# A change to a kernel

A Trainium2 kernel in raw Bass. Each change is traced through the code before it is run; then its result is given, and at the end why.

## The inputs

The reference program's inputs, by name, type and shape:

~~~text
x: float32 [64, 64, 1024]
cond_512: float32 [64, 128]
L0_cond_weights: float32 [4, 64, 64, 3]
L0_cond_biases: float32 [4, 64]
L0_cond_mod_w: float32 [4, 64, 128]
L0_cond_mod_b: float32 [4, 64]
L1_cond_weights: float32 [4, 64, 64, 3]
L1_cond_biases: float32 [4, 64]
L1_cond_mod_w: float32 [4, 64, 128]
L1_cond_mod_b: float32 [4, 64]
L2_cond_weights: float32 [4, 64, 64, 3]
L2_cond_biases: float32 [4, 64]
L2_cond_mod_w: float32 [4, 64, 128]
L2_cond_mod_b: float32 [4, 64]
L3_cond_weights: float32 [4, 64, 64, 3]
L3_cond_biases: float32 [4, 64]
L3_cond_mod_w: float32 [4, 64, 128]
L3_cond_mod_b: float32 [4, 64]
~~~

## The kernel

This version passes the check below. Parts that the changes do not touch are left out, as marked.

~~~python
from contextlib import ExitStack
import numpy as np
import concourse.bass as bass
from concourse import mybir
F32 = mybir.dt.float32
F32R = mybir.dt.float32r
ALU = mybir.AluOpType
ACT = mybir.ActivationFunctionType
IDENT = ACT.Identity
NB, C, L, SD = 64, 64, 1024, 128
NBLK, NLAY, K = 4, 4, 3
NL = NBLK * NLAY
# ... lines 13 to 17 left out
GS = 8
NG = NB // GS
NR = 3
QS = 4
STEPS = [(p % NG, p // NG) for p in range(NG * NBLK)]
NS = len(STEPS)
NN = NS * GS
NQ = NN // QS
V_LEAD, G_LEAD = 7, 4
V_LATE, G_LATE = {0: -3, 2: 1}, {1: 0}
NW = 2
FIRST_EDGES, EDGE_SLOT, EDGE_STEPS = 16, 4, (0, 3, 5, 7)
GATHER, APPLY = 1, 2
# ... lines 31 to 44 stand in the diff
NY, NO, NS_ = 8, 3, 8
YT, OT, ST = 0, NY * C, (NY + NO) * C
NSET = NS_ * C
HEAD = NB + 2 * NL + C
SMALL = HEAD + 7 * K + (8 + 3) * K
LT = {2: 0, 0: 1, 3: 2}
NJ = 7
RJ = slice(1, 6)
HJ, H_LAST, H_EXTRA = slice(2, 7), 1, slice(0, 8, 7)
ALLBLUR = [1, 6, 15, 20, 15, 6, 1]
ZP, OP, VG, EP = 0, 2, 4, 6
# ... lines 56 to 61 left out
def blur_table():
    t = np.zeros((2 * C, NJ * K), np.float32)
    for half in range(2):
        for j in range(NJ):
# ... lines 66 to 85 left out
def build(nc, x, ends, pack, taps, w3in, small, sets, out):
    ctx = ExitStack()
    with ctx:
        def sb(name, shape, dt=F32):
            return ctx.enter_context(nc.sbuf_tensor(name, shape, dt))
        def sem(name):
            return ctx.enter_context(nc.semaphore(name))
        ps = ctx.enter_context(nc.psum_tensor("ps", [128, 8, 512], F32))
# ... lines 94 to 97 left out
        w0h = sb("w0h", [128, NW, 4, C], F32R)
        w0l = sb("w0l", [128, NW, 4, C], F32R)
        w2h = sb("w2h", [128, NW, 4, C], F32R)
        w2l = sb("w2l", [128, NW, 4, C], F32R)
        w2d = sb("w2d", [128, NW, 4, C], F32R)
        rh = sb("rh", [128, NW, NJ + 1, C], F32R)
        rl = sb("rl", [128, NW, NJ + 1, C], F32R)
        w2dl = sb("w2dl", [128, NW, 4, C], F32R)
        rd = sb("rd", [128, NW, NJ, C], F32R)
        rdl = sb("rdl", [128, NW, NJ, C], F32R)
        names = ["S0", "T1", "bz", "bx", "E1", "E2", "D3", "ub", "sbb", "c3"]
        tab = {n: sb(f"t_{n}", [128, NBLK, NB]) for n in names}
# ... lines 110 to 115 left out
        w3q = sb("w3q", [128, 2, QS, C])
        w3h = sb("w3h", [128, 2, QS, C], F32R)
        w3l = sb("w3l", [128, QS, C], F32R)
        vf = sb("vf", [128, 3, QS, C])
        vh = sb("vh", [128, 5, QS, C], F32R)
        vl = sb("vl", [128, 3, QS, C], F32R)
        gp = sb("gp", [128, QS, 4, C])
        gh = [sb(f"gh{i}", [128, QS // 2, 8, C], F32R) for i in range(3)]
        gl = [sb(f"gl{i}", [128, QS // 2, 8, C], F32R) for i in range(3)]
# ... lines 125 to 134 left out
        LC = NLAY * C
        scr = sb("scr", [128, LC * (K + 6) + 2 * NJ * C + 8 * C])
        def xcols(lo, n):
            return scr[:, lo:lo + n]
        wsq = xcols(0, LC * K)[0:C].rearrange("p (l t c) -> p l t c", l=NLAY, t=K)
        wsum = wsq[:, :, 0, :]
# ... lines 141 to 143 left out
        rf = [xcols(LC * (K + 6) + i * NJ * C, NJ * C).rearrange("p (j c) -> p j c", j=NJ) for i in range(2)]
        etmp = xcols(LC * (K + 6) + 2 * NJ * C, 8 * C).rearrange("p (j c) -> p j c", j=8)
# ... lines 146 to 148 left out
        coef = misc[:, HEAD:HEAD + 7 * K]
# ... lines 150 to 152 left out
        w2f = pk[:, :, OFF_W2:OFF_WT].rearrange("p k (j c) -> p k j c", j=4)
        wT2 = pk[:, :, OFF_WT:OFF_W1N].rearrange("p k (l t c) -> p k l t c", l=3, t=K)
        wT = wT2[0:C]
        w1n = pk[:, :, OFF_W1N:OFF_W0].rearrange("p k (t c) -> p k t c", t=K)
        w0f = pk[:, :, OFF_W0:WALL].rearrange("p k (j c) -> p k j c", j=4)
        yt = pk[:, :, YT:YT + NY * C].rearrange("p k (j c) -> p k j c", j=NY)
        ot = pk[:, :, OT:OT + NO * C].rearrange("p k (j c) -> p k j c", j=NO)
# ... lines 160 to 173 stand in the diff
        s_pack = [sem(f"s_pack{k}") for k in range(NBLK)]
        s_taps = [sem(f"s_taps{k}") for k in range(NBLK)]
        s_sets = [sem(f"s_sets{k}") for k in range(NBLK)]
        NP = NR * GS // 2
        s_in = [sem(f"s_in{i}") for i in range(NP)]
        s_out = [sem(f"s_out{i}") for i in range(NP)]
        def where(n):
# ... lines 181 to 187 left out
        def v_at(n):
            if n in V_LATE or n in V_LATE.values():
                return (V_LATE[n] + V_LEAD) // QS if n in V_LATE else None
            q, i = divmod(n + V_LEAD, QS)
            return q if i == 0 and 0 <= q < NQ else None
        def g_at(n):
            if n in G_LATE or n in G_LATE.values():
                return (G_LATE[n] + G_LEAD) // QS if n in G_LATE else None
            q, i = divmod(n + G_LEAD, QS)
            return q if i == 0 and 0 <= q < NQ else None
# ... lines 198 to 216 left out
        def loads_at(n):
            last = (NBLK - 1) * NB + NR * GS
            for m in (n + 10, n + 13):
                if m % GS == 0 and NR * GS <= m < NN and (m >= last) == (m == n + 10):
                    return range(m, m + GS, 2)
            return ()
        def setup_at(n):
            k, i = n // NB + 1, n % NB
            if k == NBLK - 1 and i == LAST_BIAS_S:
                return k, (BIAS_S,)
            return (k, (SECOND_SLOTS if k == 1 else SETUP_SLOTS).get(i, ())) if k < NBLK else (None, ())
# ... lines 228 to 231 left out
        def build_at(n):
            k, i = n // NB, n % NB
            at = [(0, BUILD_FIRST[n])] if n in BUILD_FIRST else []
            return at + ([(k + 1, BUILD[i])] if i in BUILD and k + 1 < NBLK else [])
        def sets_at(n):
# ... lines 237 to 239 left out
            return k + 1 if i == max(BUILD) + 1 and k + 1 < NBLK else None
        block = ctx.enter_context(nc.Block())
        @block.sync
        def _(sp):
            def load(n):
                p, use = pair_of(n)
                st, k, b, sl = where(n)
                if use > 1:
                    sp.wait_ge(s_out[p], 32 * (use - 1))
                    if where(n - NR * GS)[1] < NBLK - 1:
                        sp.wait_ge(s["xr"], st - NR + 1)
                if k >= 1:
                    q, made = pair_of(n - NB)
                    sp.wait_ge(s_out[q], 32 * made)
                src = out if k else x
                sp.dma_start(X[:, sl:sl + 2, :], src[b:b + 2].rearrange("b p m -> p b m")).then_inc(s_in[p], 16)
            def store(n):
                p, use = pair_of(n)
                st, k, b, sl = where(n)
                if k < NBLK - 1:
                    sp.wait_ge(s["xnew"], n + 1)
                else:
                    sp.wait_ge(s["oed"], b + 1)
                if n == NN - 1:
                    sp.wait_ge(s["xlast"], 1)
                    sp.dma_start(out[b, :, 0:M // 2], X[:, sl, 0:M // 2]).then_inc(s["olast"], 16)
                    sp.wait_ge(s["xlast"], 2)
                    sp.dma_start(out[b, :, M // 2:XW], X[:, sl, M // 2:XW]).then_inc(s_out[p], 16)
                else:
                    sp.dma_start(out[b], X[:, sl, :]).then_inc(s_out[p], 16)
            sp.dma_start(misc[:, 0:HEAD], small[:, 0:HEAD]).then_inc(s["c_small"], 16)
            sp.dma_start(misc[:, HEAD:SMALL], small[:, HEAD:SMALL]).then_inc(s["coef"], 16)
            sp.dma_start(pk[:, 0, OFF_W2:OFF_WT], pack[0, :, OFF_W2:OFF_WT]).then_inc(s["w2f"], 16)
            sp.dma_start(pk[0:C, 0, OFF_WT + K * C:OFF_W1N], taps[0, 0:C, K * C:OFF_W1N - OFF_WT]).then_inc(s["wa"], 16)
            sp.dma_start(w3f[:, 0, :, :].rearrange("p j c -> p (j c)"), w3in[:, 0:2 * C]).then_inc(s["w3in"], 16)
            sp.dma_start(pk[:, 0, OFF_W0:WALL], taps[0, :, OFF_W0 - PACK:]).then_inc(s["w0f"], 16)
            load(0)
            load(2)
            sp.wait_ge(s["rhi"], 1)
            for h in range(2):
                sp.dma_start(rd[h * C:(h + 1) * C, 0, RJ].bitcast(F32), rh[0:C, 0, HJ].bitcast(F32)).then_inc(s["rdd"], 16)
# ... lines 281 to 289 stand in the diff
            for n in range(6, 2 * GS, 2):
                load(n)
            sp.dma_start(w3f[:, 1:, :, :].rearrange("p k j c -> p (k j c)"), w3in[:, 2 * C:]).then_inc(s["w3rest"], 16)
            for n in range(2 * GS, NR * GS, 2):
                load(n)
            for k in range(1, NBLK):
                sp.dma_start(pk[:, k, 0:PACK], pack[k]).then_inc(s_pack[k], 16)
                sp.dma_start(pk[:, k, PACK:WALL], taps[k]).then_inc(s_taps[k], 16)
                if k == 1:
                    sp.dma_start(xe[:, :, :], ends).then_inc(s["xend"], 16)
            for n in range(NN + 4):
                if n < NN and sets_at(n) is not None:
                    k = sets_at(n)
                    sp.wait_ge(s["eto"], k + 1)
                    sp.dma_start(pk[:, k, ST:ST + NSET], sets[k]).then_inc(s_sets[k], 16)
# ... lines 305 to 310 left out
            for n in range(NN - NR * GS, NN, 2):
                p, use = pair_of(n)
                sp.wait_ge(s_out[p], 32 * use)
            sp.wait_ge(s["olast"], 16)
        @block.tensor
        def _(pe):
            fl = ps[:, EP:EP + 2, :].rearrange("p k n -> p (k n)")
            def twice(at, n, a, b, first=True, last=True):
                for h in range(2):
                    m = pe.matmul(fl[h * C:(h + 1) * C, at:at + n], a, b, start=first, stop=last, skip_group_check=True)
                return m
            def setup(k, stage):
# ... lines 323 to 336 left out
                elif stage == BIAS_U:
# ... lines 338 to 372 left out
            pe.wait_ge(s["wsq"], 1)
# ... lines 374 to 378 left out
            def conv0(n):
# ... lines 380 to 386 left out
                if n % NB == 0:
                    pe.wait_ge(s["w0l"], k + 1)
# ... lines 389 to 394 left out
            def convg(n):
# ... lines 396 to 398 left out
                if n == NN - 1:
                    pe.wait_ge(s["zlo"], n + 1)
                    pe.wait_ge(s["xnew"], n - 1)
                    for part, name in ((0, "cglast"), (M // 2, "convg")):
                        for j, d in enumerate((1, 0, -1, -2)):
                            c, to = slice(ZPAD + d + part, ZPAD + d + part + M // 2), ps[:, EP if part else OP + b, part:part + M // 2]
                            add(to, h[:, 2 * j:2 * j + 2, :], zh[b][:, c], first=(j == 0))
                            add(to, h[:, 2 * j:2 * j + 2, :], zl[b][:, c])
                            m = add(to, l[:, 2 * j:2 * j + 2, :], zh[b][:, c], last=(j == 3))
# ... lines 408 to 410 left out
                if n == 0:
                    pe.wait_ge(s["ghs0"], 2)
                elif i % 2 == 0 or n == 1:
                    pe.wait_ge(s["ghs"], 2 * q + 1 + i // 2)
# ... lines 415 to 419 left out
                if n == 0:
                    pe.wait_ge(s["gl0"], 1)
                elif i % 2 == 0 or n == 1:
                    pe.wait_ge(s["gl"], 2 * q + 1 + i // 2)
                for j, c in taps_at:
                    m = add(o, l[:, j:j + 2, :], zh[b][:, c], last=(j == 6))
                m.then_inc(s["convg"], 1)
            def v_products(q):
                k = STEPS[q * QS // GS][1]
                wh, wl, wd, wdl = w2h[:, k % NW], w2l[:, k % NW], w2d[:, k % NW], w2dl[:, k % NW]
                a = ps[:, VG, :].rearrange("p (o s c) -> p o s c", o=2, s=QS)
                b = ps[:, VG + 1, 0:QS * C].rearrange("p (s c) -> p s c", s=QS)
                left, right = slice(0, 2), slice(2, 4)
                pe.wait_ge(s["w2l"], k + 1)
                if q >= 1:
                    pe.wait_ge(s["gp"], q)
                pe.wait_ge(s["w3h"], q + 1)
                add(a[:, 0], wh[:, left, :], w3h[:, 0], first=True)
                add(a[:, 0], wl[:, left, :], w3h[:, 0])
                add(a[:, 1], wh[:, right, :], w3h[:, 0])
                add(a[:, 1], wl[:, right, :], w3h[:, 0])
                pe.wait_ge(s["w3l"], q + 1)
                add(a[:, 0], wh[:, left, :], w3l[:, :, :])
                add(a[:, 1], wh[:, right, :], w3l[:, :, :])
                pe.wait_ge(s["wl"], k + 1)
                add(a[:, 1], wd[:, left, :], w3h[:, 1])
                add(a[:, 1], wdl[:, left, :], w3h[:, 1], last=True)
                add(b, wd[:, right, :], w3h[:, 1], first=True)
                add(b, wdl[:, right, :], w3h[:, 1], last=True).then_inc(s["V"], 1)
            def g_products(q):
                k = STEPS[q * QS // GS][1]
                h, l, d, dl = rh[:, k % NW], rl[:, k % NW], rd[:, k % NW], rdl[:, k % NW]
                outer, fifth, inner, split = (ps[:, VG + i // 2, i % 2 * QS * C:(i % 2 + 1) * QS * C] for i in range(4))
                pairs = ((inner, 4, 0), (inner, 3, 1), (fifth, 5, 1))
                alone = ((inner, 1, 4), (fifth, 3, 4), (split, 0, 3))
                pe.wait_ge(s["rl"], k + 1)
                pe.wait_ge(s["vh"], q + 1)
# ... lines 457 to 479 stand in the diff
                    return pe.matmul(out_ap, w, a, start=first, stop=last, skip_group_check=True)
                def at(bank, slot, n=1, rows=slice(0, 128)):
                    return ps[rows, bank, slot * NB:(slot + n) * NB]
                top, low = slice(0, C), slice(C, 128)
                if stage == 0:
                    pe.wait_ge(s["xg"], k + 1)
                    pe.wait_ge(s["bv2"], k + 1)
                    for d in range(2):
                        m = mm(at(EP, 0, 3), w0f[:, k, 2 * d:2 * d + 2, :], xe[:, 3 * d:3 * d + 3, :], d == 0, d == 1)
                    m.then_inc(s["zE"], 1)
                elif stage == 1:
# ... lines 491 to 494 left out
                    for to, slot, of, first, last in ((Y_R2, 2, Z_R1, True, False), (Y_R2, 6, Z_R2, False, True),
                                                      (Y_R1, 4, Z_R1, True, True), (Y_OUT, 0, Z_L, True, True)):
                        mm(at(EP + 1, to, 1, top), yt[:, k, slot, :], ze[:, of, :], first, last)
                        mm(at(EP + 1, to, 1, low), yt[:, k, slot + 1, :], ze[:, of, :], first, last)
                    mm(at(EP + 1, Y_RX, 1, top), yt[:, k, 6, :], ze[:, Z_R1, :], True, True)
                    mm(at(EP + 1, Y_RX, 1, low), yt[:, k, 1, :], ze[:, Z_R1, :], True, False)
                    mm(at(EP + 1, Y_IN, 1, top), yt[:, k, 2, :], ze[:, Z_L, :], True, True)
                    mm(at(EP + 1, Y_RX, 1, low), yt[:, k, 5, :], ze[:, Z_R2, :], False, True).then_inc(s["yE"], 1)
# ... lines 503 to 512 left out
                else:
                    pe.wait_ge(s["se"], k + 1)
                    pe.wait_ge(s["eto"], k + 1)
                    mm(at(EP + 1, LEFT, 1, top), ot[:, k, 0, :], se[:, S_L, :], True, True)
                    mm(at(EP + 1, LEFT, 1, low), ot[:, k, 0, :], se[:, S_OUT, :], True, False)
                    mm(at(EP + 1, RIGHT, 1, top), ot[:, k, 0, :], se[:, S_R2, :], True, False)
                    mm(at(EP + 1, LEFT, 1, low), ot[:, k, 1, :], se[:, S_L, :], False, True)
                    mm(at(EP + 1, RIGHT, 1, top), ot[:, k, 1, :], se[:, S_R1, :], False, True)
                    mm(at(EP + 1, RIGHT, 1, low), ot[:, k, 2, :], se[:, S_R, :], True, True).then_inc(s["oE"], 1)
# ... lines 522 to 525 left out
            pe.wait_ge(s["z0"], 1)
            for n in range(NN):
# ... lines 528 to 534 left out
                if n == FIRST_BIAS_U:
                    setup(0, BIAS_U)
                if g_at(n) is not None and n not in G_LATE:
                    g_products(g_at(n))
# ... lines 539 to 549 left out
                if n in G_LATE:
                    g_products(g_at(n))
# ... lines 552 to 554 left out
        def _(act):
            act.dma_start(pk[0:C, 0, OFF_WT:OFF_WT + K * C], taps[0, 0:C, 0:K * C]).then_inc(s["wa2"], 16)
            act.dma_start(pk[:, 0, OFF_W1T:OFF_W2], pack[0, :, OFF_W1T:OFF_W2]).then_inc(s["w1t"], 16)
            act.dma_start(pk[:, 0, 0:OFF_W1T], pack[0, :, 0:OFF_W1T]).then_inc(s_pack[0], 16)
            def squares(k):
                act.activation(wsq[:, 0:3], wT[:, k], ACT.Square)
                act.activation(wsq[:, 3], w1T[0:C, k], ACT.Square).then_inc(s["wsq"], 1)
            def w2hi(k):
                if k >= NW:
                    act.wait_ge(s["V"], (k - NW + 1) * NB // QS)
                act.activation(w2h[:, k % NW], w2f[:, k], ACT.Copy)
                for h in range(2):
                    ins = act.activation(w2d[h * C:(h + 1) * C, k % NW], w2f[0:C, k], ACT.Copy)
                ins.then_inc(s["w2hi"], 1)
            def w0hi(k):
                if k >= NW:
                    act.wait_ge(s["conv0"], (k - NW + 1) * NB)
                act.activation(w0h[:, k % NW], w0f[:, k], ACT.Copy).then_inc(s["w0hi"], 1)
            def rhi(k):
                act.wait_ge(s["rf"], k + 1)
# ... lines 575 to 583 stand in the diff
            def w2lows():
                act.wait_ge(s["w2l"], 1)
                for h in range(2):
                    ins = act.activation(w2dl[h * C:(h + 1) * C, 0], w2l[0:C, 0].bitcast(F32), ACT.Copy)
                ins.then_inc(s["wl"], 1)
            def root(l, count):
                act.wait_ge(s["rcp"], count)
                act.activation(dall[:, l, :], tmp[:, l, :], ACT.Sqrt).then_inc(s["sqrt"], 1)
            def setup(k, stage):
                if stage == SQUARES:
# ... lines 594 to 597 left out
                    w2hi(k)
                    w0hi(k)
                elif stage == RECIP:
                    root(slice(0, NLAY), k + NPART)
                elif stage == SPLIT_W:
                    rhi(k)
                    rdouble(k)
            def xhi(n):
                st, k, b, sl = where(n)
                act.wait_ge(s["S0"], k + 1)
# ... lines 608 to 614 left out
                act.activation(xh[n % 3][:, 0:XW], X[:, sl, :], ACT.Copy, scale=tab["S0"][:, k, b:b + 1]) \
                    .then_inc(s["xhi"], 1)
            def zhi(n):
# ... lines 618 to 625 left out
                act.activation(zh[n % 2][:, ZPAD:ZPAD + M], ps[:, ZP + n % 2, :], IDENT,
                               bias=tab["bx"][:, k, b:b + 1]).then_inc(s["zhi"], 1)
# ... lines 628 to 632 left out
            def w3hi(q):
                act.wait_ge(s["w3q"], q + 1)
                if q >= 1:
                    act.wait_ge(s["V"], q)
                act.activation(w3h[:, :, :, :], w3q[:, :, :, :], ACT.Copy).then_inc(s["w3h"], 1)
            def vhi(q):
                act.wait_ge(s["vf"], q + 1)
# ... lines 640 to 648 stand in the diff
            def ghi(h):
                act.wait_ge(s["gp"], h // 2 + 1)
                if h >= 3:
                    act.wait_ge(s["convg"], 2 * (h - 2))
                src, dst = gp[:, 2 * (h % 2):2 * (h % 2) + 2, :, :], gh[h % 3]
# ... lines 654 to 659 stand in the diff
                act.activation(dst[:, 0:8:2, :], src, ACT.Copy).then_inc(s["gh" + of], 1)
                odd = act.activation(dst[C:128, 1:8:2, :], src[0:C], ACT.Copy)
                if i:
                    odd = act.activation(dst[0:C, 1:6:2, :], src[C:128, 1:4, :], ACT.Copy)
                odd.then_inc(s["ghs" + of], 1)
            act.wait_ge(s["warm"], 1)
            act.activation(warm[:, :], warm[:, :], ACT.Sqrt)
            act.wait_ge(s["wa2"], 16)
            act.activation(wsq[:, LT[2]], wT[:, 0, LT[2]], ACT.Square).then_inc(s["wsq2"], 1)
            act.wait_ge(s["c_small"], 16)
            act.wait_ge(s["Sp2"], 1)
            act.activation(ssq[:, 2, :], ps[0:C, EP, 2 * NB:3 * NB], ACT.Square, bias=vec[0:C, 2:3]).then_inc(s["sq2"], 1)
            act.wait_ge(s["wa"], 16)
            act.activation(wsq[:, 1:3], wT[:, 0, 1:3], ACT.Square)
            act.wait_ge(s["w1t"], 16)
            act.activation(wsq[:, 3], w1T[0:C, 0], ACT.Square).then_inc(s["wsq"], 1)
            act.wait_ge(s["w2f"], 16)
            act.activation(w2h[:, 0], w2f[:, 0], ACT.Copy).then_inc(s["w2hi"], 1)
# ... lines 678 to 681 left out
            act.activation(tab["S0"][:, 0, :], sall[:, 0, :], ACT.Copy).then_inc(s["S0"], 1)
            for h in range(2):
                act.activation(w2d[h * C:(h + 1) * C, 0], w2f[0:C, 0], ACT.Copy)
            w3hi(0)
            w2lows()
            act.wait_ge(s["Dp01"], 1)
            act.wait_ge(s["Dp"], 1)
            for layers in (PARTS[1], PARTS[2]):
                act.activation(var[:, layers, :], ps[:, EP + 1, layers.start * NB:layers.stop * NB]
                               .rearrange("p (l b) -> p l b", b=NB), IDENT, bias=eps[:, 0:1], scale=SCALE * SCALE) \
                    .then_inc(s["var0"], 1)
            act.wait_ge(s["w0f"], 16)
# ... lines 694 to 710 stand in the diff
            zhi(2)
            vends(1)
            xhi(3)
            xhi(4)
            w3hi(2)
            for n in range(2, NN):
                if n > 2 and v_at(n - 2) is not None:
                    vends(v_at(n - 2))
                if n + 3 < NN:
                    xhi(n + 3)
                if n + 1 < NN:
                    zhi(n + 1)
                for half in range(2):
                    if n - 1 - half >= 0 and g_at(n - 1 - half) is not None:
                        ghi(2 * g_at(n - 1 - half) + half)
# ... lines 726 to 735 left out
        def _(dve):
            chain, scaled = [0], [0]
# ... lines 738 to 743 left out
            fl = ps[:, EP:EP + 2, :].rearrange("p k n -> p (k n)")
# ... lines 745 to 748 left out
            def styles(k):
                dve.tensor_copy(tab["S0"][:, k, :], sall[:, 0, :]).then_inc(s["S0"], 1)
# ... lines 751 to 756 left out
            def setup(k, stage):
                T = {n: t[:, k, :] for n, t in tab.items()}
# ... lines 759 to 761 left out
                if stage == SQUARES:
                    dve.wait_ge(s["wsq"], k + 1)
                    link(dve.tensor_tensor(wsum, wsq[:, :, 0, :], wsq[:, :, 1, :], ALU.add))
                    dve.tensor_tensor(wsum, wsum, wsq[:, :, 2, :], ALU.add).then_inc(s["ws"], 1)
# ... lines 766 to 782 left out
                    dve.tensor_tensor(T["T1"], dall[:, 0, :], dall[:, 1, :], ALU.mult)
# ... lines 784 to 790 left out
                elif stage in (R_TAP0, R_TAP1, R_TAP2):
# ... lines 792 to 797 left out
                    elif t == 2:
                        dve.tensor_tensor(rf[0][:, RJ], rf[0][:, RJ], rf[1][:, RJ], ALU.add).then_inc(s["rf"], 1)
                elif stage == SPLIT_W:
                    dve.wait_ge(s["w2hi"], k + 1)
                    dve.wait_ge(s["w0hi"], k + 1)
                    dve.tensor_tensor(w0l[:, k % NW], w0f[:, k], w0h[:, k % NW].bitcast(F32), ALU.subtract).then_inc(s["w0l"], 1)
                    dve.tensor_tensor(w2l[:, k % NW], w2f[:, k], w2h[:, k % NW].bitcast(F32), ALU.subtract).then_inc(s["w2l"], 1)
                    for h in range(2):
                        ins = dve.tensor_tensor(w2dl[h * C:(h + 1) * C, k % NW], w2f[0:C, k], w2h[0:C, k % NW].bitcast(F32), ALU.subtract)
                    ins.then_inc(s["wl"], 1)
                elif stage == SPLIT_R:
                    dve.wait_ge(s["rhi"], k + 1)
                    dve.tensor_tensor(rl[:, k % NW, HJ], rf[0][:, RJ], rh[:, k % NW, HJ].bitcast(F32), ALU.subtract).then_inc(s["rl"], 1)
                    dve.tensor_tensor(rl[:, k % NW, H_EXTRA], rf[0][:, 1:3], rh[:, k % NW, H_EXTRA].bitcast(F32), ALU.subtract)
                    dve.tensor_tensor(rl[C:128, k % NW, H_LAST], rf[0][0:C, NJ - 2], rh[0:C, k % NW, NJ - 1].bitcast(F32), ALU.subtract)
                    for h in range(2):
                        ins = dve.tensor_tensor(rdl[h * C:(h + 1) * C, k % NW, RJ], rf[0][0:C, RJ],
                                                rh[0:C, k % NW, HJ].bitcast(F32), ALU.subtract)
                    ins.then_inc(s["rt"], 1)
                elif stage == BIAS_U:
# ... lines 818 to 833 left out
            def xlo(n):
                st, k, b, sl = where(n)
                dve.wait_ge(s["xhi"], n + 1)
                dve.scalar_tensor_tensor(xl[n % 3][:, 0:XW], X[:, sl, :], tab["S0"][:, k, b:b + 1],
                                         xh[n % 3][:, 0:XW].bitcast(F32), ALU.mult, ALU.subtract).then_inc(s["xlo"], 1)
            def zlo(n):
                st, k, b, sl = where(n)
                dve.wait_ge(s["zhi"], n + 1)
                dve.scalar_tensor_tensor(zl[n % 2][:, ZPAD:ZPAD + M], ps[:, ZP + n % 2, :], tab["bx"][:, k, b:b + 1],
                                         zh[n % 2][:, ZPAD:ZPAD + M].bitcast(F32), ALU.add, ALU.subtract) \
                    .then_inc(s["zlo"], 1)
            def xnew(n):
# ... lines 846 to 849 left out
                dve.scalar_tensor_tensor(X[:, sl, 0:M], ps[:, OP + n % 2, :], tab["D3"][:, k, b:b + 1], X[:, sl, 0:M],
                                         ALU.mult, ALU.add).then_inc(s["xnew"], 1)
            def xlast():
                n = NN - 1
                st, k, b, sl = where(n)
                dve.wait_ge(s["oed"], b + 1)
                for part, name in ((0, "cglast"), (1, "convg")):
                    dve.wait_ge(s[name], 1 if part == 0 else n + 1)
                    c = slice(M // 2, M) if part else slice(0, M // 2)
                    dve.scalar_tensor_tensor(X[:, sl, c], ps[:, EP if part else OP + n % 2, c], tab["D3"][:, k, b:b + 1], X[:, sl, c],
                                             ALU.mult, ALU.add).then_inc(s["xlast"], 1)
            def vfull(q):
# ... lines 862 to 875 stand in the diff
                st, k, b, sl = where(q * QS)
                dve.wait_ge(s["G"], q + 1)
                if q >= 1:
                    dve.wait_ge(s["ghs"], 2 * q)
                pg = ps[:, VG:VG + 2, :].rearrange("p k (o s c) -> p s (k o) c", s=QS, c=C)
                c = part or slice(0, QS)
                t1 = tab["T1"][:, k, b:b + QS].unsqueeze(2).unsqueeze(3).broadcast_to([128, QS, 4, C])[:, c]
# ... lines 883 to 893 stand in the diff
                dve.tensor_tensor(dst[:, :, 0:8:2, :], gp[:, 2 * (h % 2):2 * (h % 2) + 2, :, :],
                                  gh[h % 3][:, :, 0:8:2, :].bitcast(F32), ALU.subtract).then_inc(s["glr"], 1)
                dve.wait_ge(s["glr"], h + 1)
                dve.tensor_copy(dst[C:128, :, 1:8:2, :], dst[0:C, :, 0:8:2, :].bitcast(F32))
                dve.tensor_copy(dst[0:C, :, 1:6:2, :], dst[C:128, :, 2:8:2, :].bitcast(F32)).then_inc(s["gl"], 1)
            def edge(k, stage):
                def t(name, n):
                    return tab[name][:, k, :].unsqueeze(1).broadcast_to([128, n, NB])
                def got(bank, n):
                    return ps[:, bank, 0:n * NB].rearrange("p (e s) -> p e s", s=NB)
                if stage == 0:
                    dve.wait_ge(s["zE"], k + 1)
# ... lines 906 to 922 left out
            def w3first():
                dve.wait_ge(s["w3in"], 16)
                e = tab["E2"][:, 0, 0:QS].unsqueeze(1).unsqueeze(3).broadcast_to([128, 2, QS, C])
                w = w3f[:, 0, :, :].unsqueeze(2).broadcast_to([128, 2, QS, C])
                dve.tensor_tensor(w3q[:, :, :, :], w, e, ALU.mult).then_inc(s["w3q"], 1)
            def w3first_low():
                dve.wait_ge(s["w3h"], 1)
                hi = w3h[:, :, :, :].bitcast(F32)
                dve.tensor_tensor(w3l[:, :, :], w3q[:, 0], hi[:, 0], ALU.subtract)
                dve.tensor_tensor(w3h[C:128, 1], w3q[C:128, 1], hi[C:128, 1], ALU.subtract).then_inc(s["w3l"], 1)
            def glo_first(i):
                of = "" if i else "0"
                dve.wait_ge(s["gh" + of], 1)
                src, hi, dst = gp[:, i], gh[0][:, i], gl[0][:, i]
                dve.tensor_tensor(dst[:, 0:8:2, :], src, hi[:, 0:8:2, :].bitcast(F32), ALU.subtract).then_inc(s["glr" + of], 1)
                dve.wait_ge(s["glr" + of], 1)
                dve.tensor_copy(dst[C:128, 1:8:2, :], dst[0:C, 0:8:2, :].bitcast(F32))
                dve.tensor_copy(dst[0:C, 1:6:2, :], dst[C:128, 2:8:2, :].bitcast(F32)).then_inc(s["gl" + of], 1)
            def first_var(layers):
                lo, hi = 512 + layers.start * NB, 512 + layers.stop * NB
                link(dve.tensor_scalar(var[:, layers, :], fl[:, lo:hi].rearrange("p (l b) -> p l b", b=NB),
# ... lines 944 to 949 left out
            T0 = {n: t[:, 0, :] for n, t in tab.items()}
            bias0 = [vec[:, NL + l:NL + l + 1].broadcast_to([128, NB]) for l in range(NLAY)]
            dve.wait_ge(s["c_small"], 16)
            dve.wait_ge(s["coef"], 16)
            dve.wait_ge(s["w1t"], 16)
            for t in range(2):
                w = w1T[:, 0, t, :].unsqueeze(1).broadcast_to([128, 5, C])
                dve.tensor_tensor(rf[t][:, RJ], w, bc(coef.rearrange("p (j t) -> p j t", t=K)[:, RJ, t], C), ALU.mult) \
                    .then_inc(s["rp"], 1)
# ... lines 959 to 968 left out
            dve.wait_ge(s["w2hi"], 1)
            dve.tensor_tensor(w2l[:, 0], w2f[:, 0], w2h[:, 0].bitcast(F32), ALU.subtract).then_inc(s["w2l"], 1)
            link(dve.tensor_tensor(T0["E1"], sall[:, 2, :], sall[:, 1, :], ALU.mult))
            w3first_low()
            dve.wait_ge(s["rp"], 3)
            dve.tensor_tensor(rf[0][:, RJ], rf[0][:, RJ], rf[1][:, RJ], ALU.add).then_inc(s["rf"], 1)
            dve.wait_ge(s["var0"], 1)
            recip(PARTS[1], 2)
            vfull(0)
            xlo(0)
            vlo(0)
            newton(PARTS[1], 2)
            dve.tensor_tensor(T0["T1"], dall[:, 0, :], dall[:, 1, :], ALU.mult)
            link(dve.scalar_tensor_tensor(tmp[:, 0, :], var[:, 0, :], 1.0 / (SCALE * SCALE), dall[:, 0, :], ALU.mult, ALU.mult))
# ... lines 983 to 995 stand in the diff
            vfull(1)
            dve.wait_ge(s["var0"], 2)
            recip(PARTS[2], 3)
            vlo(1)
            newton(PARTS[2], 3)
            link(dve.tensor_copy(T0["D3"], dall[:, 3, :]))
            glo(1)
# ... lines 1003 to 1009 stand in the diff
                    xlo(n + 3)
                xnew(n - 1)
                if n + 1 < NN:
                    zlo(n + 1)
                if v_at(n - 1) is not None:
                    vlo(v_at(n - 1))
                if edge_at(n)[0] is not None:
# ... lines 1017 to 1021 left out
                    setup(k, stage)
                if n == FIRST_TABLES:
                    first_tables()
                if n == FIRST_BIAS_U:
                    setup(0, BIAS_U)
                for half in range(2):
                    if n - 1 - half >= 0 and g_at(n - 1 - half) is not None:
                        glo(2 * g_at(n - 1 - half) + half)
# ... lines 1030 to 1036 stand in the diff
            counts, open_ = {"w3q": 1, "w3l": 1, "rp": 2}, {}
            def sig(ins, name="chp", by=1):
                ins.then_inc(s[name], by)
                counts[name] = open_[name] = counts.get(name, 0) + by
            def fence():
                for name, n in open_.items():
                    pool.wait_ge(s[name], n)
                open_.clear()
            def link(ins):
                sig(ins)
# ... lines 1047 to 1049 left out
            sig(pool.memset(warm[:, :], 0.0), "warm")
            for a in (zh[0], zh[1], zl[0], zl[1]):
                for cols in (slice(0, ZPAD), slice(ZPAD + M, ZPAD + M + 2)):
                    pads(a, cols)
            for a in gh + gl:
                link(pool.memset(a[0:C, :, 7, :].bitcast(F32), 0.0))
            link(pool.memset(gp[C:128, :, 0, :], 0.0))
            sig(pool.memset(ye[0:C, Q_R1, :], 0.0), "z0")
            for a in (rh, rl):
                link(pool.memset(a[0:C, :, H_LAST, :].bitcast(F32), 0.0))
            for a in (rd, rdl):
                link(pool.memset(a[:, :, 0, :].bitcast(F32), 0.0))
            pool.wait_ge(s["coef"], 16)
            pool.wait_ge(s["w1t"], 16)
            pool.wait_ge(s["rp"], 2)
            w = w1T[:, 0, 2, :].unsqueeze(1).broadcast_to([128, 5, C])
            c = coef.rearrange("p (j t) -> p j t", t=K)[:, RJ, 2].unsqueeze(2).broadcast_to([128, 5, C])
            link(pool.tensor_tensor(etmp[:, RJ], w, c, ALU.mult))
            sig(pool.tensor_tensor(rf[1][:, RJ], rf[1][:, RJ], etmp[:, RJ], ALU.add), "rp")
            pool.wait_ge(s["rf"], 1)
            pool.wait_ge(s["w0hi"], 1)
# ... lines 1071 to 1076 stand in the diff
                    pool.wait_ge(s["e2"], k)
                    pool.wait_ge(s["w3rest"], 16)
                pool.wait_ge(s["w3l"], q)
                e = tab["E2"][:, k, b:b + QS].unsqueeze(1).unsqueeze(3).broadcast_to([128, 2, QS, C])
                w = w3f[:, k, :, :].unsqueeze(2).broadcast_to([128, 2, QS, C])
                sig(pool.tensor_tensor(w3q[:, :, :, :], w, e, ALU.mult), "w3q")
            def w3lo(q):
                pool.wait_ge(s["w3h"], q + 1)
                fence()
                hi = w3h[:, :, :, :].bitcast(F32)
                link(pool.tensor_tensor(w3h[C:128, 1], w3q[C:128, 1], hi[C:128, 1], ALU.subtract))
                sig(pool.tensor_tensor(w3l[:, :, :], w3q[:, 0], hi[:, 0], ALU.subtract), "w3l")
            def build(k, i):
                if i == 0:
                    if k == 0:
                        pool.wait_ge(s["wb"], 32)
                        pool.wait_ge(s["wa"], 16)
                    if k >= 1:
                        pool.wait_ge(s["rt"], k)
                    pool.wait_ge(s["rl"], k + 1)
                    pool.wait_ge(s["wl"], k + 1)
                    pool.wait_ge(s["w2l"], k + 1)
                dst, src = ((yt[:, k], w1n[:, k]), (ot[:, k], wT2[:, k, LT[3]]))[i]
                of = (slice(0, NY), slice(NY, NY + NO))[i]
                n = of.stop - of.start
                for t in range(K):
                    w = src[:, t, :].unsqueeze(1).broadcast_to([128, n, C])
                    c = ecoef[:, of, t].unsqueeze(2).broadcast_to([128, n, C])
                    link(pool.tensor_tensor(etmp[:, 0:n] if t else dst, w, c, ALU.mult))
                    if t:
                        sig(pool.tensor_tensor(dst, dst, etmp[:, 0:n], ALU.add), ("ety", "eto")[i] if t == K - 1 else "chp")
                        fence()
            def tap_sums(k):
                if k == 0:
                    pool.wait_ge(s["wa2"], 16)
                    pool.wait_ge(s["wa"], 16)
# ... lines 1113 to 1116 left out
                sig(pool.tensor_tensor(wts[:, :, :], wts[:, :, :], wT[:, k, :, 2, :], ALU.add), "wts")
            def per_sample(name, k, cols):
                return tab[name][:, k, :].unsqueeze(1).broadcast_to([128, cols, NB])
            def gather(st):
# ... lines 1121 to 1123 left out
                for i, (a, b) in enumerate(ENDS):
                    sig(pool.tensor_copy(xr[:, i:6:3, g * GS:(g + 1) * GS], xv[:, :, a:b + 1].rearrange("p s c -> p c s")),
# ... lines 1126 to 1149 left out
                sig(pool.tensor_tensor(xe[:, :, :], xe[:, :, :], per_sample("S0", k, 6), ALU.mult), "xg")
# ... lines 1151 to 1153 left out
                sig(pool.tensor_tensor(ze[:, :, :], ze[:, :, :], per_sample("T1", k, 3), ALU.mult), "ze")
# ... lines 1155 to 1206 left out
            pool.wait_ge(s["gl0"], 1)
# ... lines 1208 to 1298 left out
~~~

## The check

Each version is built for the chip and then run in the instruction-level simulator with its race detector on. The run must end, and the outputs must be finite and agree with the reference within bounds. A version can fail by a data race, a semaphore race, a deadlock, NaN or inf, wrong values, a read of memory that it has not written, or a refusal by the build. The simulator fills memory that was never written with NaN and refuses most reads of bytes that still belong to an earlier tile.

## Change 1, to the kernel above

~~~diff
--- before.py
+++ after.py
@@ -31,14 +31,14 @@
 TAP_SUMS, FIRST_TAP_SUMS = 21, 4
 PARTS = (slice(2, 3), slice(0, 2), slice(3, 4))
 NPART = len(PARTS)
-BUILD = {36: 0, 40: 1}
+BUILD = {48: 0, 52: 1}
 BUILD_FIRST = {12: 0, 16: 1}
 SQUARES, STYLE, DEMOD, NEWTON, TABLES, BIAS_U, BIAS_S, SPLIT_W, R_TAP0, R_TAP1, R_TAP2, SPLIT_R, RECIP = range(13)
-SECOND_SLOTS = {16: (SQUARES, R_TAP0), 27: (RECIP, R_TAP1), 28: (NEWTON,), 30: (R_TAP2,), 31: (TABLES,), 32: (SPLIT_W,),
-                33: (BIAS_U, SPLIT_R)}
-SETUP_SLOTS = {8: (SQUARES, R_TAP0), 19: (RECIP, R_TAP1), 20: (NEWTON,), 22: (R_TAP2,), 23: (TABLES,), 24: (SPLIT_W,),
-               25: (BIAS_U, SPLIT_R)}
-LAST_BIAS_S, FIRST_BIAS_U, FIRST_TABLES = 26, 8, 6
+SECOND_SLOTS = {15: (SQUARES, R_TAP0), 27: (RECIP,), 31: (NEWTON,), 35: (R_TAP1, R_TAP2), 39: (TABLES,), 43: (SPLIT_W,),
+                47: (BIAS_U, SPLIT_R)}
+SETUP_SLOTS = {3: (SQUARES, R_TAP0), 15: (RECIP,), 19: (NEWTON,), 23: (R_TAP1, R_TAP2), 27: (TABLES,), 31: (SPLIT_W,),
+               35: (BIAS_U, SPLIT_R)}
+LAST_BIAS_S, FIRST_BIAS_U, FIRST_TABLES = 39, 8, 6
 OFF_MW, OFF_W1T, OFF_W2, OFF_WT, OFF_W1N, OFF_W0 = 0, 256, 448, 704, 1280, 1472
 PACK = OFF_WT
 WALL = OFF_W0 + 4 * C
@@ -160,14 +160,14 @@
         st_ = pk[:, :, ST:ST + NSET].rearrange("p k (j c) -> p k j c", j=NS_)
         s = {n: sem(f"s_{n}") for n in [
             "c_small", "w3in",
-            "w2hi", "w0hi", "wl", "w2l", "w0l", "rp", "rf", "rhi", "rl", "rt", "rdd", "S0", "wsq", "w1t", "w2f", "wa2", "wa", "coef", "w0f", "wb", "w3rest",
+            "w2hi", "w0hi", "wl", "w2l", "w0l", "rp", "rf", "rhi", "rl", "rt", "rdd", "rhx", "rlx", "S0", "wsq", "w1t", "w2f", "wa2", "wa", "coef", "w0f", "wb", "w3rest",
             "ws", "wts", "Sp", "sq", "Dp", "var", "rcp", "var0", "sqrt", "e2", "warm",
             "Sp2", "sall", "wsq2", "sq2", "Dp2", "Dp01",
             "bv1", "bp1", "bv2", "bp2", "tabs",
             "z0", "bx0", "idle",
             "xhi", "xlo", "conv0", "zhi", "zlo", "convg", "cglast", "xnew", "xlast", "olast",
             "xb", "oed", "ety", "eto",
-            "w3q", "w3h", "w3l", "V", "vf", "vh", "vh2", "vl", "vends", "G", "gx", "gp0", "gp", "gh0", "ghs0", "glr0", "gl0", "gh", "ghs", "glr", "gl",
+            "w3q", "w3h", "w3l", "V", "vf", "vh", "vh2", "vlp", "vl", "vends", "G", "gx", "gp0", "gz0", "gp", "gh0", "ghs0", "glr0", "gl0", "gh", "ghs", "glr", "gl",
             "xend", "xr", "xg", "zE", "zv", "ze", "yE", "yv", "ye", "sE", "sv", "se", "oE", "ov", "en",
             "eap",
             "dve_set", "chp"]}
@@ -281,9 +281,7 @@
             sp.wait_ge(s["rl"], 1)
             for h in range(2):
                 sp.dma_start(rdl[h * C:(h + 1) * C, 0, RJ].bitcast(F32), rl[0:C, 0, HJ].bitcast(F32)).then_inc(s["rdd"], 16)
-            for a in (rh, rl):
-                sp.dma_start(a[:, 0, H_EXTRA].bitcast(F32), a[:, 0, 2:4].bitcast(F32)).then_inc(s["rdd"], 16)
-                sp.dma_start(a[C:128, 0, H_LAST].bitcast(F32), a[0:C, 0, NJ - 1].bitcast(F32)).then_inc(s["rdd"], 16)
+            sp.dma_start(rl[C:128, 0, H_LAST].bitcast(F32), rl[0:C, 0, NJ - 1].bitcast(F32)).then_inc(s["rdd"], 16)
             load(4)
             sp.dma_start(pk[C:128, 0, OFF_WT:OFF_W1N], taps[0, C:128, 0:OFF_W1N - OFF_WT]).then_inc(s["wb"], 16)
             sp.dma_start(pk[:, 0, OFF_W1N:OFF_W0], taps[0, :, OFF_W1N - PACK:OFF_W0 - PACK]).then_inc(s["wb"], 16)
@@ -457,23 +455,26 @@
                 for i, (at, j, o) in enumerate(pairs):
                     add(at, h[:, j:j + 2, :], vh[:, o, :, :], first=i in (0, 2))
                     add(at, l[:, j:j + 2, :], vh[:, o, :, :])
-                pe.wait_ge(s["vl"], q + 1)
+                pe.wait_ge(s["vlp"], q + 1)
                 for at, j, o in pairs:
                     add(at, h[:, j:j + 2, :], vl[:, o, :, :])
                 if k == 0:
                     if q == 0:
-                        pe.wait_ge(s["rdd"], 128)
+                        pe.wait_ge(s["rdd"], 80)
+                        pe.wait_ge(s["rhx"], 1)
+                        pe.wait_ge(s["rlx"], 1)
                 else:
                     pe.wait_ge(s["rt"], k)
+                pe.wait_ge(s["vl"], q + 1)
                 for at, j, o in alone:
                     add(at, d[:, j:j + 2, :], vh[:, o, :, :])
                     add(at, dl[:, j:j + 2, :], vh[:, o, :, :])
                 add(split, h[:, 6:8, :], vh[:, 0, :, :])
                 add(split, l[:, 6:8, :], vh[:, 0, :, :])
                 add(split, h[:, 6:8, :], vl[:, 0, :, :])
+                pe.wait_ge(s["vends"], q + 1)
                 add(outer, h[:, 0:2, :], vh[:, 2, :, :])
                 add(outer, l[:, 0:2, :], vh[:, 2, :, :])
-                pe.wait_ge(s["vends"], q + 1)
                 add(outer, h[:, 0:2, :], vl[:, 2, :, :]).then_inc(s["G"], 1)
             def edge(k, stage):
                 def mm(out_ap, w, a, first, last):
@@ -575,9 +576,11 @@
                 if k >= NW:
                     act.wait_ge(s["G"], (k - NW + 1) * NB // QS)
                 return act.activation(rh[:, k % NW, HJ], rf[0][:, RJ], ACT.Copy)
+            def rextra(k):
+                act.activation(rh[:, k % NW, H_EXTRA], rf[0][:, 1:3], ACT.Copy)
+                return act.activation(rh[C:128, k % NW, H_LAST], rf[0][0:C, NJ - 2], ACT.Copy)
             def rdouble(k):
-                act.activation(rh[:, k % NW, H_EXTRA], rf[0][:, 1:3], ACT.Copy)
-                act.activation(rh[C:128, k % NW, H_LAST], rf[0][0:C, NJ - 2], ACT.Copy)
+                rextra(k)
                 for h in range(2):
                     ins = act.activation(rd[h * C:(h + 1) * C, k % NW, RJ], rf[0][0:C, RJ], ACT.Copy)
                 ins.then_inc(s["rhi"], 1)
@@ -640,9 +643,9 @@
                 if q >= 1:
                     act.wait_ge(s["G"], q)
                 act.activation(vh[:, 0:2, :, :], vf[:, 0:2, :, :], ACT.Copy).then_inc(s["vh"], 1)
-                act.activation(vh[C:128, 2, :, :], vf[0:C, 2, :, :], ACT.Copy)
                 act.activation(vh[0:C, 2:5, :, :], vf[0:C, 0:3, :, :], ACT.Copy).then_inc(s["vh2"], 1)
             def vends(q):
+                act.activation(vh[C:128, 2, :, :], vf[0:C, 2, :, :], ACT.Copy)
                 act.wait_ge(s["vl"], q + 1)
                 act.activation(vl[0:C, 2, :, :], vl[0:C, 0, :, :].bitcast(F32), ACT.Copy)
                 act.activation(vl[C:128, 2, :, :], vh[C:128, 4, :, :].bitcast(F32), ACT.Copy).then_inc(s["vends"], 1)
@@ -654,6 +657,16 @@
                 act.activation(dst[:, :, 0:8:2, :], src, ACT.Copy).then_inc(s["gh"], 1)
                 act.activation(dst[C:128, :, 1:8:2, :], src[0:C], ACT.Copy)
                 act.activation(dst[0:C, :, 1:6:2, :], src[C:128, :, 1:4, :], ACT.Copy).then_inc(s["ghs"], 1)
+            def gends_first(c):
+                of = ps[:, VG, 0:QS * C].rearrange("p (s c) -> p s c", s=QS)
+                if c.start == 0:
+                    act.wait_ge(s["G"], 1)
+                for i in range(c.start, c.stop):
+                    act.activation(gp[0:C, i, 0], of[C:128, i], ACT.Copy, scale=tab["T1"][C:128, 0, i:i + 1])
+                act.wait_ge(s["gx"], 2 * (c.start + 1))
+                for i in range(c.start, c.stop):
+                    last = act.activation(gp[0:C, i, 3], of[0:C, i], ACT.Copy, scale=tab["T1"][0:C, 0, i:i + 1])
+                last.then_inc(s["gp0" if c.start < 2 else "gp"], 1)
             def ghi_first(i):
                 act.wait_ge(s["gp0"], i + 1)
                 src, dst, of = gp[:, i], gh[0][:, i], "" if i else "0"
@@ -694,17 +707,21 @@
             w0hi(0)
             rhi(0).then_inc(s["rhi"], 1)
             xhi(0)
+            act.wait_ge(s["z0"], 1)
+            rextra(0).then_inc(s["rhx"], 1)
             root(PARTS[1], 2)
             vhi(0)
             xhi(1)
             vends(0)
             zhi(0)
-            act.wait_ge(s["z0"], 1)
+            gends_first(slice(0, 1))
             ghi_first(0)
             w3hi(1)
             xhi(2)
             zhi(1)
+            gends_first(slice(1, 2))
             ghi_first(1)
+            gends_first(slice(2, 4))
             ghi(1)
             vhi(1)
             root(PARTS[2], 3)
@@ -862,14 +879,14 @@
                 st, k, b, sl = where(q * QS)
                 dve.wait_ge(s["V"], q + 1)
                 if q >= 1:
-                    dve.wait_ge(s["vl"], q)
+                    dve.wait_ge(s["vends"], q)
                 e = tab["E1"][:, k, b:b + QS].unsqueeze(1).unsqueeze(3).broadcast_to([128, 3, QS, C])
                 pv = ps[:, VG:VG + 2, :].rearrange("p k (o s c) -> p (k o) s c", s=QS, c=C)[:, 0:3]
                 dve.tensor_tensor(vf[:, :, :, :], pv, e, ALU.mult).then_inc(s["vf"], 1)
             def vlo(q):
                 hi = vh[:, :, :, :].bitcast(F32)
                 dve.wait_ge(s["vh"], q + 1)
-                dve.tensor_tensor(vl[:, 0:2], vf[:, 0:2], hi[:, 0:2], ALU.subtract)
+                dve.tensor_tensor(vl[:, 0:2], vf[:, 0:2], hi[:, 0:2], ALU.subtract).then_inc(s["vlp"], 1)
                 dve.wait_ge(s["vh2"], q + 1)
                 dve.tensor_tensor(vh[C:128, 3:5], vf[0:C, 1:3], hi[0:C, 3:5], ALU.subtract).then_inc(s["vl"], 1)
             def gscale(q, part=None):
@@ -883,11 +900,13 @@
                 top, low = slice(0, C), slice(C, 128)
                 dve.tensor_tensor(gp[:, c, 1:4], pg[:, c, 1:4], t1[:, :, 1:4], ALU.mult).then_inc(s["gx"], 1)
                 scaled[0] += 2
-                dve.tensor_tensor(gp[top, c, 0], pg[low, c, 0], t1[low, :, 0], ALU.mult)
+                if q:
+                    dve.tensor_tensor(gp[top, c, 0], pg[low, c, 0], t1[low, :, 0], ALU.mult)
                 dve.wait_ge(s["gx"], scaled[0] - 1)
                 dve.tensor_tensor(gp[top, c, 1], gp[top, c, 1], gp[top, c, 3], ALU.add).then_inc(s["gx"], 1)
-                dve.wait_ge(s["gx"], scaled[0])
-                return dve.tensor_tensor(gp[top, c, 3], pg[top, c, 0], t1[top, :, 0], ALU.mult)
+                if q:
+                    dve.wait_ge(s["gx"], scaled[0])
+                    dve.tensor_tensor(gp[top, c, 3], pg[top, c, 0], t1[top, :, 0], ALU.mult).then_inc(s["gp"], 1)
             def glo(h):
                 dve.wait_ge(s["gh"], h + 1)
                 dst = gl[h % 3]
@@ -983,13 +1002,13 @@
             dve.tensor_tensor(T0["bx"], tmp[:, 0, :], bias0[0], ALU.mult).then_inc(s["bx0"], 1)
             xlo(1)
             dve.wait_ge(s["bx0"], 1)
-            gscale(0, slice(0, 1)).then_inc(s["gp0"], 1)
+            gscale(0, slice(0, 1))
             zlo(0)
             dve.wait_ge(s["gh0"], 1)
             dve.tensor_copy(gh[0][0:C, 0, 1:6:2, :], gh[0][C:128, 0, 2:8:2, :].bitcast(F32)).then_inc(s["ghs0"], 1)
-            gscale(0, slice(1, 2)).then_inc(s["gp0"], 1)
+            gscale(0, slice(1, 2))
             glo_first(0)
-            gscale(0, slice(2, 4)).then_inc(s["gp"], 1)
+            gscale(0, slice(2, 4))
             xlo(2)
             zlo(1)
             glo_first(1)
@@ -1003,7 +1022,7 @@
             xlo(3)
             zlo(2)
             xnew(0)
-            gscale(1).then_inc(s["gp"], 1)
+            gscale(1)
             xlo(4)
             for n in range(2, NN):
                 if n + 3 < NN:
@@ -1030,7 +1049,7 @@
                 if v_at(n) is not None:
                     vfull(v_at(n))
                 if g_at(n) is not None:
-                    gscale(g_at(n)).then_inc(s["gp"], 1)
+                    gscale(g_at(n))
             xlast()
         @block.gpsimd
         def _(pool):
@@ -1071,6 +1090,7 @@
             sig(pool.tensor_tensor(w0l[:, 0], w0f[:, 0], w0h[:, 0].bitcast(F32), ALU.subtract), "w0l")
             pool.wait_ge(s["rhi"], 1)
             sig(pool.tensor_tensor(rl[:, 0, HJ], rf[0][:, RJ], rh[:, 0, HJ].bitcast(F32), ALU.subtract), "rl")
+            sig(pool.tensor_tensor(rl[:, 0, H_EXTRA], rf[0][:, 1:3], rh[:, 0, 2:4].bitcast(F32), ALU.subtract), "rlx")
             def w3s(q):
                 st, k, b, sl = where(q * QS)
                 if k >= 1:
~~~

### Trace

1. The hunks in order.
 - Schedule constants: `BUILD` to 48/52, new `SECOND_SLOTS`, `SETUP_SLOTS`, `LAST_BIAS_S` 39.
 - New semaphores `rhx`, `rlx`, `vlp`, `gz0`.
 - SP: four copies of rh/rl extras become one, into `rl[C:128,0,H_LAST]`.
 - PE `g_products`: `vlp` first, `rdd` 80, `rhx`, `rlx`; `vl` before `alone`; `vends` before the first `outer` add.
 - ACT: `rextra`; the `vh[C:128,2]` write moves from `vhi` to `vends`; new `gends_first` reads bank VG and writes `gp[0:C,i,0]` and `gp[0:C,i,3]`; prologue order and the `z0` wait.
 - DVE: `vfull` waits `vends`; `vlo` raises `vlp`; `gscale` does the end columns only for q >= 1 and raises `gp` itself.
 - Pool: writes `rl[:,0,H_EXTRA]`, raises `rlx`.

2. Does `rdd` still reach its wait? SP issues two `rd` copies, two `rdl` copies and one `rl` copy: 5 x 16 = 80, the full sum. A partial sum is never waited on, so sharing the semaphore is harmless.

3. Are the rh/rl extras written for block 0, with the same values? `H_EXTRA` is slots 0 and 7. The old copy took slots 2:4, which hold `rf[0][:,1:3]`, since `HJ` 2:7 matches `RJ` 1:6. `rextra(0)` rounds the same columns. `H_LAST` on C:128 takes `rf[0][0:C, 5]`, the value behind slot 6. Pool subtracts `rh[:,0,2:4]` after `rhi` 1, and the rounded values equal those of slots 0 and 7. SP writes rl slot 1 on C:128 after `rl` 1, while Pool writes slots 0 and 7: disjoint bytes. The Pool memset of slot 1 covers only 0:C, disjoint from `rextra`.

4. Can DVE overwrite `rf[0]` (block 1, `R_TAP0`, now n = 15) under the new reads? PE waits `rhx` 1 and `rlx` 1 before finishing q = 0 and raising `G`; DVE passes `dve.wait_ge(s["G"], q + 1)` long before n = 15. Both reads are therefore ordered.

5. `g_products` operand by operand. `pairs` reads vh 0 and 1 (`vh`) and vl 0 and 1 (`vlp`, raised by their writer). `alone` reads vh 3 and 4: rows 0:C come with `vh2`, which `vlo` waits on before raising `vl`; rows C:128 are the write that raises `vl`. `split` needs slots 6 and 7 (`rhx`, `rlx`). `outer` reads vh[2] and vl[2], now fully behind `vends`, whose first activation writes vh[C:128,2]. For k >= 1, `rt` still covers the extras.

6. Does the late read of `vf[0:C,2]` in `vends` race with the next `vfull`? `dve.wait_ge(s["vends"], q)` holds it. Deadlock test: `vfull(1)` follows `vends(0)`, which needs `vlo(0)`, earlier on DVE. `v_at` gives q = 2 at n = 2, q = 3 at n = 5, q = 4 at n = 9. `vends(2)` sits at ACT n = 4 and needs `vlo(2)` at DVE n = 3; `vfull(3)` sits at DVE n = 5. The last, q = 63, is at n = 245, so `vends(63)` at 247 is inside the loop. No cycle appears.

7. `gends_first` counts. DVE's three parts raise `gx` to 2, 4 and 6; ACT waits 2*(0+1), 2*(1+1), 2*(2+1), which match. The value 2 comes from the add that reads `gp[top,c,3]`, so ACT overwrites column 3 only after that read. `gp0` reaches 1 and 2, and `gp` reaches 1 after slice 2:4. For q >= 1, `gscale` raises `gp` on its last write, and callers dropped their `then_inc`: one per q. `gz0` is never used.

8. Values and operands of `gends_first`. `of` is the first half of VG, which is `pg[:, :, 0]`; input partitions C:128 take the T1 scale from C:128, and 0:C from 0:C, as DVE did. A [P,1] pointer scale on a Copy activation is already used in `xhi`. T1 is written before `bx0` rises on DVE; ACT has done `zhi(0)`, which uses `bx`, though the wait lines of `zhi` are left out. `gp[C:128,:,0]` keeps its zeros from before `z0`, now awaited earlier.

9. Consumers of `gp`. `glo_first` waits `gh0`/`gh`, raised after ACT's writes and reads. `gscale(1)` waits `ghs` 2, after `ghi(1)`. `v_products(1)` waits `gp` 1, which follows ACT's VG reads and, through `gx` 6, DVE's. So PE's overwrite of VG is ordered.

10. New cycle? `gp` 1 now needs ACT past `w3hi(1)`, `xhi(2)` and `zhi(1)`, the last needing conv0(1). DVE did `xlo(1)` before `gscale(0)`, so conv0(1) has that input. PE's order of conv0(1) against `v_products(1)` is in left-out lines. DVE waits for `gh0` before the second part, and ACT reaches it after `gx` 2. The printed lines show no cycle.

11. Bank VG under two engines: ACT's first copies wait only for `G` 1, while DVE's `pg[:, c, 1:4]` read (column 1 is the second half of VG) also waits for `G` 1. Nothing orders these two reads. The Trainium skill's PSUM page says that a ScalarE read and a VectorE read of one bank and quadrant collide on silicon. There are no changed bytes between the two reads; they clash only under a rule that counts reads against reads. Whether the check's detector applies that rule is not shown. This remains the main exposure. The column 0 and column 3 writes of `gp` touch different bytes from DVE's at that time.

12. Schedule tables. The stage order stays SQUARES, RECIP, NEWTON, R_TAPs, TABLES, SPLIT_W, BIAS_U/SPLIT_R. For k = 1 SPLIT_R is at 47 and build at 48, so `rt` comes first; for k >= 2 they are at 35 and 48. `sets_at` moves to 53, after build 52, which raises `eto`. `LAST_BIAS_S` 39 is not a key of `SETUP_SLOTS`, so nothing is dropped. R_TAP1 and R_TAP2 now run in one slot; their inner links, and the EP sharing between setup and edges, are in left-out lines.

13. Weighing. Every moved read has a line that closes it, and counts agree. The riskiest new access is ACT's VG read in `gends_first` beside DVE's; its data is closed by `G` 1 and `gx`, and its reuse by `gp` 1, but the two reads stay unordered. As a pair of reads it is not a data conflict in memory, so a pass is the likelier forecast, with B as the main alternative and a hidden slot clash in the new tables behind it.

Verdict before the run: it passes the check (chance of passing: 64 in 100).

### Result

The version failed with a data race.

~~~text
PsumBankConflict: PSUM bank conflict (core 0): Activation READ(ps) and the earlier DVE READ(ps) both use PSUM bank 4, partitions 64-95, and nothing orders them: the earlier instruction is DVE instruction #31 and engine Activation is only synchronized with DVE instructions through #29.
Prior Instruction I-13931 : DVE TensorTensor wait:S[s_G]>=1 out=[dt.float32@gp_set+64:[[1024, 128], [1, 192]]] in=[dt.float32@ps_set+2304:[[4096, 128], [256, 3], [1, 64]], dt.float32@t_T1_set:[[256, 128], [1, 1], [0, 3], [0, 64]]] op=AluOpType.mult  update:S[s_gx]++1
Current Instruction I-10239 : ACT Activation wait:S[s_G]>=1 out=[dt.float32@gp_set:[[1024, 64], [1, 64]]] in=[dt.float32@ps_set+264192:[[4096, 64], [1, 64]], 0, dt.float32@t_T1_set+16384:[[256, 64], [1, 1]], 0] func=ActivationFunctionType.Copy 
~~~

## Trying a fix

Step 11 found it: ACT's copy at 264192 and DVE #31's read at 2304 share bank 4. ACT needs this part's first `gx` count before its copies. `gh0` holds DVE's second part; its third needs `gp0` 2, since the same slip recurs there.

~~~diff
--- before.py
+++ after.py
@@ -662,4 +662,5 @@
                 if c.start == 0:
                     act.wait_ge(s["G"], 1)
+                act.wait_ge(s["gx"], 2 * c.start + 1)
                 for i in range(c.start, c.stop):
                     act.activation(gp[0:C, i, 0], of[C:128, i], ACT.Copy, scale=tab["T1"][C:128, 0, i:i + 1])
@@ -1009,4 +1010,5 @@
             gscale(0, slice(1, 2))
             glo_first(0)
+            dve.wait_ge(s["gp0"], 2)
             gscale(0, slice(2, 4))
             xlo(2)
~~~

`gx` 1, 3 and 5 put each DVE bank read before ACT's copies; `gh0` 1 and `gp0` 2 put the next DVE part after them. The new DVE wait delays `xlo(2)` behind `zhi(1)`, but `gl0` and `xlo(1)` are already issued, so a cycle is unlikely. The larger risk is a second fault in the left-out setup and edge lines under the new tables. Chance of passing: 74 in 100.

The patched version passed the check.

The run confirms that the two waits remove the reported conflict and that no deadlock or further fault shows in the simulator; the patched version was not run on a chip. The patch cures the fault and keeps `gends_first`. It gives up the overlap of ACT's column 0 copies with DVE's read of the same part, and holds DVE's third part and `xlo(2)` until `gp0` reaches 2. Neither wait was tested alone.

## Why change 1 failed

The Trainium skill's PSUM page decides the case: two engines may not access one bank × quadrant unordered, two reads included, whatever the columns. Before the change, DVE alone read these products in VG after `G`, and ACT read only `gp`, after `gp0` or `gp`.

A chip would be exposed too: the PSUM page measured ScalarE-read against VectorE-read on one bank × quadrant raising `PSUM_COLLISION` (status 1004), with mostly wrong data, when accesses overlap. Whether these two overlap on a chip is not run, but no line of the failing version prevents it.

The trace in hindsight. Step 11 found the exact pair and that "Nothing orders these two reads", then step 13 discounted it: "As a pair of reads it is not a data conflict in memory". The assumption was that the detector might not count reads against reads. The PSUM page says that on the chip they count, and it was available before the run. A place where no line orders two engines on one bank should have carried the verdict. Step 13's "Every moved read has a line that closes it" is therefore false for ACT's read of VG. Step 12's "The stage order stays" is also inexact, since `R_TAP1` moves from before `NEWTON` to after it, but the message does not concern that.

Step 11 also named only the first part. In `gends_first(slice(1, 2))` and `gends_first(slice(2, 4))` the column 0 loop had no wait of its own, so those copies were exposed to DVE's read of the same part. Between parts, `gh0` already held DVE's second read behind ACT's first part, but nothing held DVE's third read behind ACT's second; the patched version orders all of these.

Step 10's claim that ACT reaches `gh0` "after `gx` 2" is right, and it bears on the order between the first two parts, not on the order within one.

To carry over. When a change moves part of a PSUM evacuation to another engine, check that every pair of accesses by two engines to the same bank and 32-partition quadrant is ordered by a wait, reads against reads included, even if the columns differ.
